# A change to a kernel

A Trainium2 kernel in raw Bass. Each change is traced through the code before it is run; then its result is given, and at the end why.

## The inputs

From the reference program:

~~~python
kernel_name = 'mk_xattn_ffn_d1_seqx_r2_393e41'
_drawn_inputs = setup_inputs
def setup_inputs(seed: int=0):
    np.random.seed(seed)
    _w = jnp.asarray
    def _rec_inputs():
        import jax
        import jax.numpy as jnp
        _rk = jax.random.key(seed)
        x = -0.0003929 + 0.9999 * jax.random.normal(jax.random.fold_in(_rk, 1), (32, 512, 512), jnp.float32)
        _lenS = 512 - jax.random.randint(jax.random.fold_in(_rk, 7), (32,), 0, max(1, 512 // 4) + 1, jnp.int32)
        _lenS2 = 512 - jax.random.randint(jax.random.fold_in(_rk, 8), (32,), 0, max(1, 512 // 4) + 1, jnp.int32)
        _ctx_1024P = jax.random.normal(jax.random.fold_in(_rk, 11), (32, 16, 512), jnp.float32)
        _ctx_1024c = jax.random.dirichlet(jax.random.fold_in(_rk, 511), 0.3 * jnp.ones((16,), jnp.float32), (32, 512))
        _ctx_1024t = jnp.einsum('bsk,bkd->bsd', _ctx_1024c, _ctx_1024P)
        _ctx_1024t = _ctx_1024t * jax.lax.rsqrt(jnp.mean(jnp.square(_ctx_1024t)) + 1e-12) * 0.953939
        ctx_1024 = -1.52775e-05 + 0.999936 * (_ctx_1024t + 0.3 * jax.random.normal(jax.random.fold_in(_rk, 611), (32, 512, 512), jnp.float32))
        return (x, ctx_1024)
    x, ctx_1024 = _rec_inputs()
    def _L0_xattn_setup():
        import jax, jax.numpy as jnp
        import numpy as np
        DIM = 512
        key = jax.random.key(seed)
        k1, k2, k3, k4 = jax.random.split(key, 4)
        decoder_states = jax.random.normal(k1, (32, 256, DIM), dtype=jnp.float32)
        encoder_states = jax.random.normal(k2, (32, 512, DIM), dtype=jnp.float32)
        bound = 1.0 / np.sqrt(2 * DIM)
        mlp_weight = jax.random.uniform(k3, (1, 2 * DIM), minval=-bound, maxval=bound, dtype=jnp.float32)
        mlp_bias = jax.random.uniform(k4, (1,), minval=-bound, maxval=bound, dtype=jnp.float32)
        return {'decoder_states': decoder_states, 'encoder_states': encoder_states, 'step': 0, 'mlp_weight': mlp_weight, 'mlp_bias': mlp_bias}
    _L0_xattn_all = _L0_xattn_setup()
    _L0_xattn_in = {k: v for k, v in _L0_xattn_all.items() if k in ('mlp_weight', 'mlp_bias')}
    del _L0_xattn_all
    def _L0_ffn_setup():
        import jax, jax.numpy as jnp
        import numpy as np
        B, S, H, E = (2, 4096, 512, 8)
        SCALE = 0.5
        key = jax.random.key(seed)
        k1, k2 = jax.random.split(key)
        x = jax.random.normal(k1, (B, S, H), dtype=jnp.float32)
        gate_w = jax.random.normal(k2, (E, H), dtype=jnp.float32) * 0.02
        coeff = SCALE * (1.0 + 0.05 * jnp.arange(E, dtype=jnp.float32))
        expert_w = coeff[:, None, None] * jnp.eye(H, dtype=jnp.float32)
        return {'x': x, 'gate_w': gate_w, 'expert_w': expert_w}
    _L0_ffn_all = _L0_ffn_setup()
    _L0_ffn_in = {k: v for k, v in _L0_ffn_all.items() if k in ('gate_w', 'expert_w')}
    del _L0_ffn_all
    return {'x': x, 'ctx_1024': ctx_1024, 'L0_xattn_mlp_weight': _L0_xattn_in['mlp_weight'], 'L0_xattn_mlp_bias': _L0_xattn_in['mlp_bias'], 'L0_ffn_gate_w': _L0_ffn_in['gate_w'], 'L0_ffn_expert_w': _L0_ffn_in['expert_w']}
def setup_inputs(seed=0):
    import zlib
    import numpy as np
    out = dict(_drawn_inputs(seed))
    spreads = {}
    factors = {}
    for name, (base, spread) in spreads.items():
        noise = np.random.default_rng([zlib.crc32(name.encode()), seed]).standard_normal(out[name].shape)
        drawn = base * np.exp(spread * noise) if base else spread * noise
        out[name] = jnp.asarray(drawn.astype(out[name].dtype))
    for name, factor in factors.items():
        out[name] = (out[name] * factor).astype(out[name].dtype)
    return out
~~~

## The kernel

This version passes the check below. Parts that the changes do not touch are left out, as marked.

~~~python
import concourse.bass as bass
from concourse import mybir
from contextlib import ExitStack
import numpy as np
FP32 = mybir.dt.float32
FP16 = mybir.dt.float16
BF16 = mybir.dt.bfloat16
I32 = mybir.dt.int32
U32 = mybir.dt.uint32
ALU = mybir.AluOpType
ACT = mybir.ActivationFunctionType
AX = mybir.AxisListType
P = 128
B, S, H, E = 32, 512, 512, 8
N = B * S
HC = H // P
TS = 8
STEP_TOKENS = TS * P
NS = N // STEP_TOKENS
NG = (N + E * (P - 1)) // P // TS + 1
QUEUE = N + P
DUMMY = E * QUEUE
ENTRIES = DUMMY + TS * P
# ... lines 24 to 28 left out
def constants():
# ... lines 30 to 49 left out
    at, cols, out = 0, {}, []
    for name, a in parts.items():
        a = np.broadcast_to(np.asarray(a, np.float32), (P, np.asarray(a).shape[1]))
        cols[name] = (at, at + a.shape[1])
        at += a.shape[1]
        out.append(a)
    return np.ascontiguousarray(np.concatenate(out, 1)), cols
ROUTE = ["scores_copied", "enc_copied", "stat_diff", "stat_sum", "enc_hi", "enc_rest", "enc_mid",
         "enc_parts", "enc_rows0", "enc_rows1", "stat_diff2", "var4", "scores", "best", "is_best",
         "key", "best_key", "onehot", "rstd", "d_scaled", "enc_table", "payload_d", "payload",
         "next_ids", "rank", "rank_own", "counts", "entry_f", "entry"]
PICK = ["full_i", "full", "avail", "prefix_terms", "prefix", "passed", "start0", "expert_f", "start1",
        "chosen", "start_terms", "start_f", "entry", "expert", "taken", "done", "scale_terms", "scale"]
STATS = ["rstd", "ln_scale", "ln_bias", "base_scale", "base_bias"]
KEEP = ["ids_out", "ids_mix"]
def build(nc, x, ctx, mlp_weight, mlp_bias, gate_w, expert_w, const, cols, out):
    x_rows = x.rearrange("b s h -> (b s) h")
    out_rows = out.rearrange("b s h -> (b s) h")
    queue = nc.dram_tensor("queue", [ENTRIES, 2], I32, kind="Internal").ap()
    with ExitStack() as stack:
        def sb(name, shape, dt):
            return stack.enter_context(nc.sbuf_tensor(name, shape, dt))
        def pb(name, shape, dt):
            return stack.enter_context(nc.psum_tensor(name, shape, dt))
        def sem(name):
            return stack.enter_context(nc.semaphore(name))
        cst = sb("cst", [P, const.shape[1]], FP32)
        def table(name):
            return cst[:, cols[name][0]:cols[name][1]]
# ... lines 79 to 82 left out
        w_hi = sb("w_hi", [P, E, HC * H], FP16)
        w_lo = sb("w_lo", [P, E, HC * H], FP16)
# ... lines 85 to 90 left out
        w_max = sb("w_max", [P, E], FP32)
# ... lines 92 to 94 left out
        w_scale = sb("w_scale", [P, E], I32)
        w_unscale = sb("w_unscale", [P, E], I32)
# ... lines 97 to 126 left out
        entry = sb("entry", [P, TS], U32)
# ... lines 128 to 132 left out
        done = sb("done", [P, E], FP32)
# ... lines 134 to 137 left out
        chosen = sb("chosen", [P, TS, E], FP32)
        start0 = sb("start0", [P, E], FP32)
        start1 = sb("start1", [P, E], FP32)
        start_t = sb("start_t", [P, TS, E], FP32)
        start_f = sb("start_f", [P, TS], FP32)
        taken = sb("taken", [P, E], FP32)
        scale_t = sb("scale_t", [P, TS, E], FP32)
        pick_entry = sb("pick_entry", [P, NG * TS], I32)
        pick_expert = sb("pick_expert", [P, NG * TS], I32)
        pick_scale = sb("pick_scale", [P, NG * TS], FP32)
        meta = sb("meta", [P, TS, 2], I32)
# ... lines 149 to 151 left out
        x_got = sb("x_got", [P, TS, H], FP32)
        x1 = sb("x1", [P, TS, H], FP32)
# ... lines 154 to 162 left out
        ids_mix = sb("ids_mix", [P, TS], U32)
        ids_out = sb("ids_out", [P, TS], U32)
        ln2 = sb("ln2", [P, 2, H], FP32)
        hiT = sb("hiT", [P, 2, HC * P], FP16)
# ... lines 167 to 172 stand in the diff
        ps_route = pb("ps_route", [P, 512], FP32)
        ps_bcast = pb("ps_bcast", [P, H], FP32)
        ps_lnT = pb("ps_lnT", [P, HC * P], FP32)
        ps_mm = pb("ps_mm", [P, 2, H], FP32)
# ... lines 177 to 182 left out
        small_in = sem("small_in")
        gate_in = sem("gate_in")
        queue_fill = sem("queue_fill")
        queue_filled = sem("queue_filled")
        tables_set = sem("tables_set")
        rows_clear = sem("rows_clear")
        gate_chain = sem("gate_chain")
        gate_T = sem("gate_T")
        w_in = [sem(f"w_in{k}") for k in range(2)]
        w_maxed = sem("w_maxed")
        w_allmax = sem("w_allmax")
        w_chain = sem("w_chain")
        w_T = sem("w_T")
        w_hi_set = sem("w_hi_set")
        w_lo_set = sem("w_lo_set")
        got_clear = sem("got_clear")
# ... lines 199 to 205 left out
        route = sem("route")
# ... lines 207 to 209 left out
        std1_set = sem("std1_set")
        queued = sem("queued")
        pool_waited = sem("pool_waited")
        sp_waited = sem("sp_waited")
        pick = sem("pick")
        meta_in = [sem(f"meta_in{j}") for j in range(TS)]
        got = [sem(f"got{j}") for j in range(TS)]
        keep = sem("keep")
        batch_set = sem("batch_set")
        oh_set = sem("oh_set")
        oh_T = sem("oh_T")
        oh_T_copied = sem("oh_T_copied")
        enc_bcast = sem("enc_bcast")
        x1_set = sem("x1_set")
# ... lines 224 to 234 left out
        stored = [sem(f"stored{k}") for k in range(4)]
        def route_at(s, name):
            return s * len(ROUTE) + (ROUTE.index(name) + 1)
        def pick_at(g, name):
            return g * len(PICK) + (PICK.index(name) + 1)
        def half_at(chain, g, h, name):
# ... lines 241 to 246 stand in the diff
            return not isinstance(k, int) or k > 0
        block = stack.enter_context(nc.Block())
        @block.sync
        def _(sp):
            sp.dma_start(cst[:, :], const).then_inc(const_in, 16)
            sp.wait_ge(rows_clear, 1)
# ... lines 253 to 260 left out
            def alone(semaphore, value):
                sp.wait_ge(semaphore, value)
                sp.sem_inc(sp_waited, 1)
            def load_half(s, h):
                if later(s):
                    alone(x_T, tile_no(s - 1, 4 * h + 4))
                    alone(x_stats, tile_no(s - 1, 4 * h + 4))
                    alone(ctx_dotted, tile_no(s - 1, 4 * h + 4))
                src = 2 * s + h
                for dst, dram, arrived in ((x_in, x, x_loaded[h]), (c_in, ctx, c_loaded[h])):
# ... lines 271 to 304 stand in the diff
                step(t)
            for t in range(NS - 1, NG + 4):
                step(t)
            for k in range(4):
                sp.wait_ge(stored[k], 16 * (NG * TS // 4))
        @block.gpsimd
# ... lines 311 to 328 stand in the diff
                                        bounds_check=ENTRIES - 1, oob_is_err=False).then_inc(queued, 16)
            def gather(g, j):
                if later(g):
                    plain(tile_no(g - 1, j + 1), x1_set)
                plain(16 * (g + 1), meta_in[j])
                pool.indirect_dma_start(x_got[:, j, :], None, x_rows,
                                        bass.IndirectOffsetOnAxis(ap=meta[:, j, 0:1].bitcast(U32), axis=0),
                                        bounds_check=N - 1, oob_is_err=False).then_inc(got[j], 16)
            def scatter(g, j):
                plain(half_at(KEEP, g + 1, j // 4, "ids_out"), keep)
                plain(tile_no(g, j + 1), res_set)
# ... lines 340 to 359 stand in the diff
            with pool.Fori(5, NS) as t:
                step(t)
            for t in range(NS, NG + 4):
                step(t)
            scatter(NG - 1, 7)
# ... lines 365 to 376 stand in the diff
                    act.wait_ge(stats, half_at(STATS, g - 1, h, "rstd"))
                nc.scalar.activation(x1_std[:, 4 * h:4 * h + 4], x1_ss[:, 4 * h:4 * h + 4], ACT.Sqrt,
                                     bias=eps[:, :], scale=1.0 / H).then_inc(std2_set, 1)
            def std_x(s):
                act.wait_ge(route, route_at(s, "var4"))
                nc.scalar.activation(st_std[:, :], st_var4[:, :], ACT.Sqrt, bias=eps[:, :],
                                     scale=0.25).then_inc(std1_set, 1)
# ... lines 384 to 389 left out
            def square(g, j):
                n = tile_no(g, j)
                act.wait_ge(nmean_set, n + 1)
                if later(g):
                    act.wait_ge(std2_set, 2 * (g - 1) + j // 4 + 1)
                if j >= 1 or later(g):
                    act.wait_ge(squared, n)
                nc.scalar.activation(junk_a[:, :], x1[:, j, :], ACT.Square, bias=x1_nmean[:, j:j + 1],
                                     accum_out=x1_ss[:, j:j + 1]).then_inc(squared, 1)
            def high(g, j):
                n = tile_no(g, j)
                act.wait_ge(ln_T, n + 1)
                if j >= 2 or later(g):
                    act.wait_ge(multiplied, n - 1)
                nc.scalar.activation(hiT[:, j % 2, :], ps_lnT[:, :], ACT.Copy).then_inc(hi_set, 1)
            def make_base(g, j):
                n = tile_no(g, j)
                act.wait_ge(stats, half_at(STATS, g, j // 4, "base_bias"))
                if j >= 4 or later(g):
                    act.wait_ge(res_set, n - 3)
                nc.scalar.activation(base[:, j % 4, :], x1[:, j, :], ACT.Identity,
                                     bias=base_bias[:, j:j + 1], scale=base_scale[:, j:j + 1])\
                  .then_inc(base_set, 1)
            def normalise(g, j):
                n = tile_no(g, j)
                act.wait_ge(stats, half_at(STATS, g, j // 4, "base_bias"))
                if j >= 2 or later(g):
                    act.wait_ge(ln_T, n - 1)
                nc.scalar.activation(ln2[:, j % 2, :], x1[:, j, :], ACT.Identity,
                                     bias=ln_bias[:, j:j + 1], scale=ln_scale[:, j:j + 1])\
                  .then_inc(ln2_set, 1)
            def copy_ohT(g, h):
                act.wait_ge(oh_T, 2 * g + h + 1)
                if later(g):
                    act.wait_ge(enc_bcast, tile_no(g - 1, 4 * h + 4))
                nc.scalar.activation(ohT[:, 4 * h:4 * h + 4, :], ps_ohT[:, :, :], ACT.Copy)\
# ... lines 426 to 451 stand in the diff
                step(t)
            for t in range(NS, NG + 4):
                step(t)
        @block.tensor
        def _(pe):
            pe.wait_ge(const_in, 16)
            ident = table("ident")
            pe.wait_ge(gate_chain, 3)
# ... lines 460 to 478 stand in the diff
                if j >= 1 or later(g):
                    pe.wait_ge(lo_set, n)
                for c in range(HC):
                    last = nc.tensor.transpose(ps_lnT[:, c * P:(c + 1) * P],
                                               ln2[:, j % 2, c * P:(c + 1) * P], ident)
                last.then_inc(ln_T, 1)
            def spread_enc(g, j):
                n = tile_no(g, j)
                if j % 4 == 0:
# ... lines 488 to 495 stand in the diff
            def transpose_x(s, j):
                n = tile_no(s, j)
# ... lines 498 to 501 left out
                for c in range(HC):
                    last = nc.tensor.transpose(ps_xT[:, c * P:(c + 1) * P],
                                               x_in[:, j, c * P:(c + 1) * P], ident)
                last.then_inc(x_T, 1)
            def score(s, j):
# ... lines 507 to 510 left out
                for c in range(HC):
                    last = nc.tensor.matmul(ps_sc[:, j, :], xT[:, j % 2, c * P:(c + 1) * P], gates[:, c, :],
                                            start=(c == 0), stop=(c == HC - 1))
                last.then_inc(scored, 1)
            def score_enc(s):
                pe.wait_ge(route, route_at(s, "enc_rows1"))
                for b in range(2):
                    for c in range(HC):
                        last = nc.tensor.matmul(ps_es[:, b, :],
                                                enc_now[:, 4 * b + c:4 * b + c + 1].to_broadcast([P, P]),
                                                gates[:, c, 0:E], start=(c == 0), stop=(c == HC - 1))
# ... lines 522 to 528 stand in the diff
                    for b in range(2):
                        last = nc.tensor.matmul(ps_enc[:, c * P:(c + 1) * P],
                                                enc_lhs[:, 4 * b + c, :, :].rearrange("p k b -> p (k b)"),
                                                ident_b[:, :], start=(b == 0), stop=(b == 1))
                last.then_inc(enc_rowed, 1)
            def rank_tokens(s):
                pe.wait_ge(route, route_at(s, "onehot"))
                for k in range(TS + 1):
                    last = nc.tensor.matmul(ps_rank.rearrange("p t e -> p (t e)"),
# ... lines 538 to 540 left out
                last.then_inc(ranked, 1)
            def transpose_onehot(g, h):
# ... lines 543 to 550 stand in the diff
            def multiply(g, j):
                n = tile_no(g, j)
                pe.wait_ge(hi_set, n + 1)
                pe.wait_ge(lo_set, n + 1)
                if j >= 2 or later(g):
                    pe.wait_ge(res_set, n - 1)
                if j == 0:
                    pe.wait_ge(pick, pick_at(g, "expert"))
                pe.wait_ge(tables_set, 1)
                e = pe.value_load(pick_expert[0:1, bass.ds(n, 1)], min_val=0, max_val=E - 1)
                k = 0
                for c in range(HC):
                    at = slice(c * H, (c + 1) * H)
                    xs = slice(c * P, (c + 1) * P)
                    for lhs, w in ((hiT, w_hi), (hiT, w_lo), (loT, w_hi)):
                        last = nc.tensor.matmul(ps_mm[:, j % 2, :], lhs[:, j % 2, xs],
                                                w[:, bass.ds(e, 1), at].rearrange("p a h -> p (a h)"),
                                                start=(k == 0), stop=(k == 3 * HC - 1))
                        k += 1
# ... lines 570 to 586 stand in the diff
                        enc_to_rows(t - 1)
                    if i == 3 and on(t - 1, NS):
# ... lines 589 to 594 stand in the diff
                step(t)
            with pe.Fori(5, NS) as t:
                step(t)
            for t in range(NS, NG + 4):
                step(t)
        @block.vector
        def _(dve):
            tt, ts, cp = nc.vector.tensor_tensor, nc.vector.tensor_scalar, nc.vector.tensor_copy
            stt, reduce = nc.vector.scalar_tensor_tensor, nc.vector.tensor_reduce
# ... lines 604 to 619 left out
            reduce(g_sum[:, :], g_rows[:, :], AX.X, ALU.add).then_inc(gate_chain, 1)
            dve.wait_ge(gate_chain, 1)
            ts(g_sum[:, :], g_sum[:, :], -1.0 / H, None, ALU.mult).then_inc(gate_chain, 1)
            dve.wait_ge(gate_chain, 2)
            ts(g_rows[:, :], g_rows[:, :], g_sum[:, :], None, ALU.add).then_inc(gate_chain, 1)
# ... lines 625 to 635 stand in the diff
                    .then_inc(w_chain, 1)
                dve.wait_ge(w_chain, 6 * e + 1)
# ... lines 638 to 656 stand in the diff
                if gap == 0:
                    dve.wait_ge(scored, tile_no(s, TS))
                    cp(sc[:, :, :], ps_sc).then_inc(route, 1)
                    dve.wait_ge(ctx_dotted, tile_no(s, TS))
# ... lines 661 to 709 left out
            def route_slot2(s, gap):
# ... lines 711 to 717 left out
                if gap == 2:
# ... lines 719 to 721 left out
                    tt(onehot, key[:, :, :], best_key[:, :].unsqueeze(2).to_broadcast([P, TS, E]),
                       ALU.is_equal).then_inc(route, 1)
                if gap == 3:
                    dve.wait_ge(std1_set, s + 1)
                    nc.vector.reciprocal(st_rstd[:, :], st_std[:, :]).then_inc(route, 1)
                if gap == 4:
                    routed(s, "rstd")
# ... lines 729 to 736 stand in the diff
                    routed(s, "d_scaled")
                    if later(s):
                        dve.wait_ge(queued, 16 * TS * s)
                    ts(payload[:, :, 1].bitcast(FP32), st_d[:, :], bias[:, :], None, ALU.add).then_inc(route, 1)
                    cp(payload[:, :, 0], next_ids[:, :]).then_inc(route, 1)
# ... lines 742 to 757 left out
            def picked(g, name):
                dve.wait_ge(pick, pick_at(g, name))
            def spread(ap):
                return ap.unsqueeze(1).to_broadcast([P, TS, E])
# ... lines 762 to 794 left out
            def pick_slot5(g, gap):
                here = bass.ds(tile_no(g, 0), TS)
                if gap == 0:
# ... lines 798 to 800 left out
                    tt(pick_entry[:, here], start_f[:, :], table("pick_entry"), ALU.add).then_inc(pick, 1)
                if gap == 1:
                    ts(pick_expert[:, here], expert_f[:, :], float(E - 1), None, ALU.min).then_inc(pick, 1)
                    reduce(taken[:, :], chosen[:, :, :].rearrange("p i e -> p e i"), AX.X, ALU.add)\
                        .then_inc(pick, 1)
                if gap == 2:
                    picked(g, "taken")
                    tt(done[:, :], done[:, :], taken[:, :], ALU.add).then_inc(pick, 1)
                    tt(scale_t[:, :, :], chosen[:, :, :], spread(w_unscale[:, :].bitcast(FP32)), ALU.mult)\
                        .then_inc(pick, 1)
                if gap == 3:
                    picked(g, "scale_terms")
                    reduce(pick_scale[:, here], scale_t[:, :, :], AX.X, ALU.add).then_inc(pick, 1)
            def stats_done(g, h, name):
                dve.wait_ge(stats, half_at(STATS, g, h, name))
            def x1_stats(g, h):
                at = slice(4 * h, 4 * h + 4)
                dve.wait_ge(std2_set, 2 * g + h + 1)
                nc.vector.reciprocal(x1_rstd[:, at], x1_std[:, at]).then_inc(stats, 1)
                if later(g):
                    dve.wait_ge(base_set, tile_no(g - 1, 4 * h + 4))
                    dve.wait_ge(ln2_set, tile_no(g - 1, 4 * h + 4))
                stats_done(g, h, "rstd")
                ts(ln_scale[:, at], x1_rstd[:, at], float(1 << LN_SHIFT), None, ALU.mult).then_inc(stats, 1)
                stt(ln_bias[:, at], x1_nmean[:, at], float(1 << LN_SHIFT), x1_rstd[:, at], ALU.mult, ALU.mult)\
# ... lines 826 to 832 stand in the diff
                        dve.wait_ge(stored[k], 16 * (2 * (g - 2) + h + 1))
# ... lines 834 to 844 stand in the diff
                at = slice(4 * h, 4 * h + 4)
                ts(batch_no[:, at], meta[:, at, 0], S.bit_length() - 1, None, ALU.logical_shift_right)\
                    .then_inc(batch_set, 1)
                dve.wait_ge(batch_set, 2 * g + h + 1)
                if h or later(g):
                    dve.wait_ge(oh_T, 2 * g + h)
                tt(oh[:, :, :], table("batch_of_col").unsqueeze(1).to_broadcast([P, 4, P]),
                   batch_no[:, at].unsqueeze(2).to_broadcast([P, 4, P]), ALU.is_equal).then_inc(oh_set, 1)
            def mix(g, j):
                n = tile_no(g, j)
                dve.wait_ge(enc_bcast, n + 1)
                dve.wait_ge(got[j], 16 * (g + 1))
                if later(g):
                    dve.wait_ge(base_set, tile_no(g - 1, j + 1))
                    dve.wait_ge(ln2_set, tile_no(g - 1, j + 1))
                    dve.wait_ge(squared, tile_no(g - 1, j + 1))
                stt(x1[:, j, :], x_got[:, j, :], meta[:, j, 1:2].bitcast(FP32), ps_bcast[:, :],
                    ALU.add, ALU.add, accum_out=x1_sum[:, j:j + 1]).then_inc(x1_set, 1)
            def negative_mean(g, j):
                dve.wait_ge(x1_set, tile_no(g, j) + 1)
                ts(x1_nmean[:, j:j + 1], x1_sum[:, j:j + 1], -1.0 / H, None, ALU.mult).then_inc(nmean_set, 1)
            def low(g, j):
                n = tile_no(g, j)
                dve.wait_ge(hi_set, n + 1)
                if j >= 2 or later(g):
                    dve.wait_ge(multiplied, n - 1)
                tt(loT[:, j % 2, :], ps_lnT[:, :], hiT[:, j % 2, :], ALU.subtract).then_inc(lo_set, 1)
            def finish(g, j):
                n = tile_no(g, j)
                dve.wait_ge(multiplied, n + 1)
                dve.wait_ge(base_set, n + 1)
                if j == 0:
                    dve.wait_ge(pick, pick_at(g, "scale"))
                if j >= 4 or later(g):
                    dve.wait_ge(stored[j % 4], 16 * (2 * g + j // 4))
                stt(res[:, j % 4, :], ps_mm[:, j % 2, :], pick_scale[:, bass.ds(n, 1)], base[:, j % 4, :],
                    ALU.mult, ALU.add).then_inc(res_set, 1)
            def dot_ctx(s, j):
                if j % 4 == 0:
                    dve.wait_ge(c_loaded[j // 4], 16 * (s + 1))
                if later(s):
                    dve.wait_ge(route, route_at(s - 1, "enc_copied"))
                stt(c_in[:, j, :], c_in[:, j, :], 1.0, w_enc[:, :], ALU.mult, ALU.mult,
                    accum_out=enc_col[:, j:j + 1]).then_inc(ctx_dotted, 1)
            def halves_stats(s, j):
                if j % 4 == 0:
                    dve.wait_ge(x_loaded[j // 4], 16 * (s + 1))
# ... lines 892 to 900 stand in the diff
                            (route_slot0, route_slot1, route_slot2, route_slot3)[i](t - 1, gap)
                    if on(t - 2, NG):
                        if i == 4:
                            pick_slot4(t - 2, gap, isinstance(t, int) and t >= NS)
                        if i == 5:
# ... lines 906 to 934 stand in the diff
                step(t)
            for t in range(NS, NG + 4):
                step(t)
            finish(NG - 1, TS - 1)
# ... lines 939 to 955 left out
~~~

## The check

Each version is built for the chip and then run in the instruction-level simulator with its race detector on. The run must end, and the outputs must be finite and agree with the reference within bounds. A version can fail by a data race, a semaphore race, a deadlock, NaN or inf, wrong values, a read of memory that it has not written, or a refusal by the build. The simulator fills memory that was never written with NaN and refuses most reads of bytes that still belong to an earlier tile.

## Change 1, to the kernel above

~~~diff
--- before.py
+++ after.py
@@ -167,6 +167,7 @@
         loT = sb("loT", [P, 2, HC * P], FP16)
         base = sb("base", [P, 4, H], FP32)
         res = sb("res", [P, 4, H], FP32)
+        w_stage = (base, res)
         ps_xT = pb("ps_xT", [P, HC * P], FP32)
         ps_scores = pb("ps_scores", [P, 512], FP32)
         ps_rows = pb("ps_rows", [P, 512], FP32)
@@ -241,6 +242,14 @@
             return (2 * g + h) * len(chain) + (chain.index(name) + 1)
         def tile_no(g, j):
             return g * TS + j
+        def mixed(t, i):
+            return t - 3 + (i - 2) // TS, (i - 2) % TS
+        def ahead(t, i, k):
+            return t - 4 + (i + k) // TS, (i + k) % TS
+        def prepared(t, i):
+            if isinstance(t, int) and t < E // 2 and i >= 4:
+                return [(2 * t + (i - 4) // 2, 2 * (i % 2) + k) for k in range(2)]
+            return []
         def on(k, count):
             return not isinstance(k, int) or 0 <= k < count
         def later(k):
@@ -271,34 +280,41 @@
                     sp.dma_start(dst[:, 4 * h:4 * h + 4, :],
                                  dram[bass.ds(src, 1), :, :].rearrange("a (j p) h -> p (a j) h", p=P))\
                       .then_inc(arrived, 16)
+            def load_weights(e):
+                if e >= 2:
+                    alone(w_lo_set, HC * (e - 1))
+                sp.dma_start(w_stage[e % 2][:, :, :], expert_w[e].rearrange("(c p) h -> p c h", p=P))\
+                  .then_inc(w_in[e % 2], 16)
+            def read_meta(g, j):
+                if later(g):
+                    alone(x1_set, tile_no(g - 1, j + 1))
+                    alone(keep, half_at(KEEP, g - 1, j // 4, "ids_mix"))
+                    alone(batch_set, 2 * (g - 1) + j // 4 + 1)
+                    alone(got[j], 16 * g)
+                at = sp.value_load(pick_entry[0:1, bass.ds(tile_no(g, j), 1)], min_val=0, max_val=ENTRIES - P)
+                sp.dma_start(meta[:, j, :], queue[bass.ds(at, P), :]).then_inc(meta_in[j], 16)
             for h in range(2):
                 load_half(0, h)
-            for e in range(E):
-                if e >= 2:
-                    alone(w_lo_set, HC * (e - 1))
-                if e == 1:
-                    alone(queue_filled, 16)
-                stage = (x_got, x1)[e % 2]
-                sp.dma_start(stage[:, 0:HC, :], expert_w[e].rearrange("(c p) h -> p c h", p=P))\
-                  .then_inc(w_in[e % 2], 16)
+                load_weights(h)
             def step(t):
                 s, g = t, t - 2
                 if on(s + 1, NS):
                     load_half(s + 1, 0)
+                if isinstance(t, int) and 2 * t + 2 < E:
+                    load_weights(2 * t + 2)
                 if on(g, NG):
                     alone(pick, pick_at(g, "entry"))
                     routed = g + 1 if not isinstance(g, int) else min(g + 1, NS - 1)
                     alone(queued, 16 * TS * (routed + 1))
-                    for j in range(TS):
-                        if later(g):
-                            alone(x1_set, tile_no(g - 1, j + 1))
-                            alone(keep, half_at(KEEP, g - 1, j // 4, "ids_mix"))
-                            alone(got[j], 16 * g)
-                        at = sp.value_load(pick_entry[0:1, bass.ds(tile_no(g, j), 1)],
-                                           min_val=0, max_val=ENTRIES - P)
-                        sp.dma_start(meta[:, j, :], queue[bass.ds(at, P), :]).then_inc(meta_in[j], 16)
+                    for j in range(6):
+                        read_meta(g, j)
                 if on(s + 1, NS):
                     load_half(s + 1, 1)
+                if isinstance(t, int) and 2 * t + 3 < E:
+                    load_weights(2 * t + 3)
+                if on(g, NG):
+                    for j in range(6, TS):
+                        read_meta(g, j)
             for t in range(5):
                 step(t)
             with sp.Fori(5, NS - 1) as t:
@@ -311,18 +327,18 @@
         def _(pool):
             nc.gpsimd.memset(x1[:, :, :].rearrange("p t h -> p (t h)").bitcast(I32)[:, 0:2 * ENTRIES // P],
                              NO_TOKEN).then_inc(queue_fill, 1)
-            for e in range(E):
+            nc.gpsimd.memset(x_got[:, :, :], 0.0).then_inc(got_clear, 1)
+            pool.wait_ge(got_clear, 1)
+            def widest(e):
                 pool.wait_ge(w_maxed, e + 1)
                 nc.gpsimd.partition_all_reduce(w_amax[:, e:e + 1], w_max[:, e:e + 1], P,
                                                bass.bass_isa.ReduceOp.absmax).then_inc(w_allmax, 1)
-            pool.wait_ge(w_lo_set, HC * (E - 1))
-            nc.gpsimd.memset(x_got[:, :, :], 0.0).then_inc(got_clear, 1)
-            pool.wait_ge(got_clear, 1)
-            pool.wait_ge(queue_filled, 16)
             def plain(value, semaphore):
                 pool.wait_ge(semaphore, value)
                 pool.sem_inc(pool_waited, 1)
             def enqueue(s, j):
+                if isinstance(s, int) and s == 0 and j == 0:
+                    pool.wait_ge(queue_filled, 16)
                 plain(route_at(s, "entry"), route)
                 pool.indirect_dma_start(queue, bass.IndirectOffsetOnAxis(ap=entry[:, j:j + 1], axis=0),
                                         payload[:, j, :], None,
@@ -340,20 +356,21 @@
                 pool.indirect_dma_start(out_rows, bass.IndirectOffsetOnAxis(ap=ids_out[:, j:j + 1], axis=0),
                                         res[:, j % 4, :], None,
                                         bounds_check=N - 1, oob_is_err=False).then_inc(stored[j % 4], 16)
-            gathers = {5: (0, 1, 2), 6: (3, 4), 7: (5, 6)}
+            gathers = {7: (0, 1, 2), 8: (3, 4), 9: (5,), 10: (6,), 11: (7,)}
             def step(t):
                 for i in range(TS):
-                    if i == 0 and on(t - 3, NG):
-                        gather(t - 3, 7)
-                    if i == 0 and on(t - 5, NG):
-                        scatter(t - 5, 7)
-                    if i > 0 and on(t - 4, NG):
-                        scatter(t - 4, i - 1)
-                    if i == 4 and on(t - 1, NS):
-                        for j in range(TS):
+                    for j in gathers.get(i + TS, ()):
+                        if on(t - 3, NG):
+                            gather(t - 3, j)
+                    if on(ahead(t, i, -1)[0], NG):
+                        scatter(*ahead(t, i, -1))
+                    if isinstance(t, int) and t < E // 2 and i in (2, 4):
+                        widest(2 * t + (i - 2) // 2)
+                    if i in (4, 5) and on(t - 1, NS):
+                        for j in range(4 * (i - 4), 4 * (i - 4) + 4):
                             enqueue(t - 1, j)
-                    if on(t - 2, NG):
-                        for j in gathers.get(i, ()):
+                    for j in gathers.get(i, ()):
+                        if on(t - 2, NG):
                             gather(t - 2, j)
             for t in range(5):
                 step(t)
@@ -365,12 +382,11 @@
         @block.scalar
         def _(act):
             act.wait_ge(tables_set, 1)
-            for e in range(E):
-                for c in range(HC):
-                    act.wait_ge(w_T, HC * e + c + 1)
-                    act.wait_ge(w_chain, 6 * (e + 1))
-                    nc.scalar.activation(w_hi[:, e, c * H:(c + 1) * H], ps_mm[:, c % 2, :], ACT.Copy,
-                                         scale=w_scale[:, e:e + 1].bitcast(FP32)).then_inc(w_hi_set, 1)
+            def split_high(e, c):
+                act.wait_ge(w_T, HC * e + c + 1)
+                act.wait_ge(w_chain, 6 * (e + 1))
+                nc.scalar.activation(w_hi[:, e, c * H:(c + 1) * H], ps_mm[:, c % 2, :], ACT.Copy,
+                                     scale=w_scale[:, e:e + 1].bitcast(FP32)).then_inc(w_hi_set, 1)
             def std_x1(g, h):
                 act.wait_ge(squared, tile_no(g, 4 * h + 4))
                 if later(g):
@@ -426,26 +442,26 @@
                   .then_inc(oh_T_copied, 1)
             def step(t):
                 for i in range(TS):
-                    if i == 0 and on(t - 4, NG):
+                    if i == 2 and on(t - 4, NG):
                         std_x1(t - 4, 1)
-                    if i == 4 and on(t - 3, NG):
+                    if i == 6 and on(t - 3, NG):
                         std_x1(t - 3, 0)
-                    if on(t - 4 + (i + 1) // TS, NG):
-                        high(t - 4 + (i + 1) // TS, (i + 1) % TS)
+                    if on(ahead(t, i, 1)[0], NG):
+                        high(*ahead(t, i, 1))
                     if on(t, NS):
                         copy_xT(t, i)
-                    if i == 1 and on(t - 3, NG):
-                        copy_ohT(t - 3, 1)
-                    if i == 7 and on(t - 2, NG):
-                        copy_ohT(t - 2, 0)
+                    if i in (1, 4) and on(t - 3, NG):
+                        copy_ohT(t - 3, i // 4)
                     if i == 2 and on(t - 1, NS):
                         std_x(t - 1)
-                    if on(t - 4 + (i + 1) // TS, NG):
-                        make_base(t - 4 + (i + 1) // TS, (i + 1) % TS)
-                    if on(t - 4 + (i + 2) // TS, NG):
-                        normalise(t - 4 + (i + 2) // TS, (i + 2) % TS)
-                    if on(t - 3, NG):
-                        square(t - 3, i)
+                    if on(ahead(t, i, 1)[0], NG):
+                        make_base(*ahead(t, i, 1))
+                    if on(ahead(t, i, 2)[0], NG):
+                        normalise(*ahead(t, i, 2))
+                    if on(mixed(t, i)[0], NG):
+                        square(*mixed(t, i))
+                    for e, c in prepared(t, i):
+                        split_high(e, c)
             for t in range(5):
                 step(t)
             with act.Fori(5, NS) as t:
@@ -460,19 +476,16 @@
             for c in range(HC):
                 last = nc.tensor.transpose(ps_lnT[:, c * P:(c + 1) * P], g_rows[:, c * P:(c + 1) * P], ident)
             last.then_inc(gate_T, 1)
-            for e in range(E):
-                stage = (x_got, x1)[e % 2]
+            pe.wait_ge(gate_chain, 4)
+            def transpose_weights(e, c):
+                n = HC * e + c
                 pe.wait_ge(w_in[e % 2], 16 * (e // 2 + 1))
-                for c in range(HC):
-                    n = HC * e + c
-                    if n >= 2:
-                        pe.wait_ge(w_lo_set, n - 1)
-                    for f in range(HC):
-                        last = nc.tensor.transpose(ps_mm[:, c % 2, f * P:(f + 1) * P],
-                                                   stage[:, f, c * P:(c + 1) * P], ident)
-                    last.then_inc(w_T, 1)
-            pe.wait_ge(gate_chain, 4)
-            pe.wait_ge(tables_set, 1)
+                if n >= 2:
+                    pe.wait_ge(w_lo_set, n - 1)
+                for f in range(HC):
+                    last = nc.tensor.transpose(ps_mm[:, c % 2, f * P:(f + 1) * P],
+                                               w_stage[e % 2][:, f, c * P:(c + 1) * P], ident)
+                last.then_inc(w_T, 1)
             def transpose_ln(g, j):
                 n = tile_no(g, j)
                 pe.wait_ge(ln2_set, n + 1)
@@ -488,8 +501,8 @@
                     pe.wait_ge(oh_T_copied, 2 * g + j // 4 + 1)
                 if j >= 1 or later(g):
                     pe.wait_ge(x1_set, n)
-                if j in (0, 3):
-                    rows = g + 1 + j // 3
+                if j in (0, 1):
+                    rows = g + 1 + j
                     pe.wait_ge(route, route_at(min(rows, NS - 1) if isinstance(g, int) else rows, "enc_table"))
                 nc.tensor.matmul(ps_bcast[:, :], ohT[:, j, :], enc_tab[:, :], start=True, stop=True)\
                   .then_inc(enc_bcast, 1)
@@ -522,7 +535,7 @@
                 last.then_inc(enc_scored, 1)
             def enc_to_rows(s):
                 if on(s - 2, NG):
-                    pe.wait_ge(oh_T_copied, 2 * (s - 2) + 2)
+                    pe.wait_ge(oh_T_copied, 2 * (s - 2) + 1)
                 if later(s):
                     pe.wait_ge(route, route_at(s - 1, "enc_table"))
                 for c in range(HC):
@@ -543,8 +556,8 @@
                 pe.wait_ge(oh_set, 2 * g + h + 1)
                 if h or later(g):
                     pe.wait_ge(oh_T_copied, 2 * g + h)
-                if h == 0 and on(g + 1, NS):
-                    pe.wait_ge(route, route_at(g + 1, "enc_table"))
+                if h == 1 and on(g + 2, NS):
+                    pe.wait_ge(route, route_at(g + 2, "enc_table"))
                 for k in range(4):
                     last = nc.tensor.transpose(ps_ohT[:, k, :], oh[:, k, :], ident_b[:, :])
                 last.then_inc(oh_T, 1)
@@ -570,17 +583,14 @@
                 last.then_inc(multiplied, 1)
             def step(t):
                 for i in range(TS):
-                    g, j = t - 4 + (i + 1) // TS, (i + 1) % TS
-                    if on(g, NG):
-                        transpose_ln(g, j)
-                    if on(t - 3, NG):
-                        spread_enc(t - 3, i)
+                    if on(ahead(t, i, 1)[0], NG):
+                        transpose_ln(*ahead(t, i, 1))
+                    if on(mixed(t, i)[0], NG):
+                        spread_enc(*mixed(t, i))
                     if on(t, NS):
                         transpose_x(t, i)
-                    if i == 1 and on(t - 3, NG):
-                        transpose_onehot(t - 3, 1)
-                    if i == 7 and on(t - 2, NG):
-                        transpose_onehot(t - 2, 0)
+                    if i in (1, 4) and on(t - 3, NG):
+                        transpose_onehot(t - 3, i // 4)
                     if i == 1 and on(t - 1, NS):
                         score_enc(t - 1)
                     if i == 2 and on(t - 1, NS):
@@ -589,6 +599,8 @@
                         rank_tokens(t - 1)
                     if on(t - 4, NG):
                         multiply(t - 4, i)
+                    for e, c in prepared(t, i):
+                        transpose_weights(e, c)
                     if on(t, NS):
                         score(t, i)
             for t in range(5):
@@ -625,11 +637,11 @@
             dve.wait_ge(gate_T, 1)
             cp(gates[:, :, :], ps_lnT[:, :].rearrange("p (c k) -> p c k", c=HC)[:, :, 0:E + 1])\
                 .then_inc(gate_chain, 1)
-            for e in range(E):
-                stage = (x_got, x1)[e % 2]
+            dve.wait_ge(small_in, 32)
+            def weights_scale(e):
                 col = slice(e, e + 1)
                 dve.wait_ge(w_in[e % 2], 16 * (e // 2 + 1))
-                reduce(w_max[:, col], stage[:, 0:HC, :], AX.XY, ALU.max, apply_absolute_value=True)\
+                reduce(w_max[:, col], w_stage[e % 2][:, :, :], AX.XY, ALU.max, apply_absolute_value=True)\
                     .then_inc(w_maxed, 1)
                 dve.wait_ge(w_allmax, e + 1)
                 ts(w_exp[:, col], w_amax[:, col].bitcast(I32), 23, None, ALU.logical_shift_right)\
@@ -638,19 +650,18 @@
                 ts(w_exp[:, col], w_exp[:, col], W_TOP + LN_SHIFT + 1, None, ALU.max).then_inc(w_chain, 1)
                 dve.wait_ge(w_chain, 6 * e + 2)
                 ts(w_exp2[:, col], w_exp[:, col], -1.0, W_TOP + 254.0, ALU.mult, ALU.add).then_inc(w_chain, 1)
+                dve.wait_ge(w_chain, 6 * e + 3)
                 ts(w_exp[:, col], w_exp[:, col], float(W_TOP + LN_SHIFT), None, ALU.subtract)\
                     .then_inc(w_chain, 1)
                 dve.wait_ge(w_chain, 6 * e + 4)
                 ts(w_scale[:, col], w_exp2[:, col], 23, None, ALU.logical_shift_left).then_inc(w_chain, 1)
                 ts(w_unscale[:, col], w_exp[:, col], 23, None, ALU.logical_shift_left).then_inc(w_chain, 1)
-                dve.wait_ge(w_chain, 6 * e + 6)
-                for c in range(HC):
-                    at = slice(c * H, (c + 1) * H)
-                    dve.wait_ge(w_hi_set, HC * e + c + 1)
-                    stt(w_lo[:, e, at], ps_mm[:, c % 2, :], w_scale[:, col].bitcast(FP32), w_hi[:, e, at],
-                        ALU.mult, ALU.subtract).then_inc(w_lo_set, 1)
-            dve.wait_ge(got_clear, 1)
-            dve.wait_ge(small_in, 32)
+            def split_low(e, c):
+                at = slice(c * H, (c + 1) * H)
+                dve.wait_ge(w_chain, 6 * (e + 1))
+                dve.wait_ge(w_hi_set, HC * e + c + 1)
+                stt(w_lo[:, e, at], ps_mm[:, c % 2, :], w_scale[:, e:e + 1].bitcast(FP32), w_hi[:, e, at],
+                    ALU.mult, ALU.subtract).then_inc(w_lo_set, 1)
             def routed(s, *names):
                 dve.wait_ge(route, max(route_at(0, name) for name in names) + s * len(ROUTE))
             def route_slot0(s, gap):
@@ -729,8 +740,8 @@
                     tt(st_d[:, :], sc[:, :, E], st_rstd[:, :], ALU.mult).then_inc(route, 1)
                 if gap == 5:
                     dve.wait_ge(enc_rowed, s + 1)
-                    if on(s - 2, NG) and later(s - 1):
-                        dve.wait_ge(enc_bcast, tile_no(s - 2, 3))
+                    if on(s - 2, NG):
+                        dve.wait_ge(enc_bcast, tile_no(s - 2, 1))
                     tt(enc_tab[:, :], enc_tab[:, :], ps_enc[:, :], ALU.add).then_inc(route, 1)
             def route_slot3(s, gap):
                 if gap == 0:
@@ -826,7 +837,7 @@
                     .then_inc(stats, 1)
                 ts(base_scale[:, at], x1_rstd[:, at], 1.0, None, ALU.add).then_inc(stats, 1)
                 tt(base_bias[:, at], x1_nmean[:, at], x1_rstd[:, at], ALU.mult).then_inc(stats, 1)
-            def keep_ids(g, h):
+            def keep_for_scatter(g, h):
                 at = slice(4 * h, 4 * h + 4)
                 if on(g - 2, NG):
                     for k in range(4):
@@ -834,11 +845,12 @@
                 if later(g):
                     dve.wait_ge(keep, half_at(KEEP, g - 1, h, "ids_mix"))
                 cp(ids_out[:, at], ids_mix[:, at]).then_inc(keep, 1 if on(g, NG) else 2)
-                if on(g, NG):
-                    for k in range(4):
-                        dve.wait_ge(meta_in[4 * h + k], 16 * (g + 1))
-                    dve.wait_ge(keep, half_at(KEEP, g, h, "ids_out"))
-                    cp(ids_mix[:, at], meta[:, at, 0].bitcast(U32)).then_inc(keep, 1)
+            def keep_from_meta(g, h):
+                at = slice(4 * h, 4 * h + 4)
+                for k in range(4):
+                    dve.wait_ge(meta_in[4 * h + k], 16 * (g + 1))
+                dve.wait_ge(keep, half_at(KEEP, g, h, "ids_out"))
+                cp(ids_mix[:, at], meta[:, at, 0].bitcast(U32)).then_inc(keep, 1)
             def onehot_batches(g, h):
                 for k in range(4):
                     dve.wait_ge(meta_in[4 * h + k], 16 * (g + 1))
@@ -892,9 +904,9 @@
                 nc.vector.bn_stats(bn[:, j, :], x_in[:, j, :]).then_inc(x_stats, 1)
             def step(t):
                 def between(i, gap):
-                    if gap == 0 and i == 0 and on(t - 4, NG):
+                    if gap == 1 and i == 2 and on(t - 4, NG):
                         x1_stats(t - 4, 1)
-                    if gap == 0 and i == 5 and on(t - 3, NG):
+                    if gap == 1 and i == 6 and on(t - 3, NG):
                         x1_stats(t - 3, 0)
                     if on(t - 1, NS):
                         if i < 4:
@@ -906,29 +918,32 @@
                             pick_slot5(t - 2, gap)
                 for i in range(TS):
                     if i in (0, 4) and on(t - 3, NG + 1):
-                        keep_ids(t - 3, i // 4)
-                    if i == 1 and on(t - 3, NG):
-                        onehot_batches(t - 3, 1)
-                    if i == 7 and on(t - 2, NG):
-                        onehot_batches(t - 2, 0)
+                        keep_for_scatter(t - 3, i // 4)
+                    if i in (1, 4) and on(t - 3, NG):
+                        keep_from_meta(t - 3, i // 4)
+                        onehot_batches(t - 3, i // 4)
+                    if isinstance(t, int) and t < E // 2 and i in (2, 4):
+                        weights_scale(2 * t + (i - 2) // 2)
                     between(i, 0)
-                    if on(t - 4 + (i - 1) // TS, NG):
-                        finish(t - 4 + (i - 1) // TS, (i - 1) % TS)
+                    if on(ahead(t, i, -1)[0], NG):
+                        finish(*ahead(t, i, -1))
                     between(i, 1)
-                    if on(t - 3, NG):
-                        mix(t - 3, i)
+                    if on(mixed(t, i)[0], NG):
+                        mix(*mixed(t, i))
                     between(i, 2)
                     if on(t, NS):
                         dot_ctx(t, i)
                     between(i, 3)
-                    if on(t - 3, NG):
-                        negative_mean(t - 3, i)
-                    if on(t - 4 + (i + 1) // TS, NG):
-                        low(t - 4 + (i + 1) // TS, (i + 1) % TS)
+                    if on(mixed(t, i)[0], NG):
+                        negative_mean(*mixed(t, i))
+                    if on(ahead(t, i, 1)[0], NG):
+                        low(*ahead(t, i, 1))
                     between(i, 4)
                     if on(t, NS):
                         halves_stats(t, i)
                     between(i, 5)
+                    for e, c in prepared(t, i):
+                        split_low(e, c)
             for t in range(5):
                 step(t)
             with dve.Fori(5, NS) as t:
~~~

### Trace

1. Diff, in order.
- w_stage = (base, res): weights staged in base (even e) and res (odd e), no longer x_got/x1.
- New helpers: mixed, ahead and prepared, where prepared spreads expert work over t=0..3, i=4..7.
- SP: load_weights(2t+2)/(2t+3) per step; read_meta split into 0..5 and 6..7, with an added batch_set wait.
- Pool: widest moved into steps at i=2,4; queue_filled wait moved to enqueue(0,0); new gather table; enqueue over i=4,5.
- ACT: split_high moved into steps; std_x1, copy_ohT, square re-timed.
- PE: transpose_weights moved into steps (ps_mm); tables_set wait removed there; enc_table and oh_T_copied waits shifted.
- DVE: weights_scale/split_low in steps; a w_chain wait added; got_clear wait removed; keep_ids split; mix delayed two slots.

2. Staging shapes. base and res are [P, 4, H] FP32 and HC = 4, so `w_stage[e % 2][:, :, :]` fits the `(c p) h -> p c h` load. Reload of e=2 waits `alone(w_lo_set, HC * (e - 1))` = 4; split_low(0,3) waited w_hi_set, which waited w_T, so the PE reads of base are over. The DVE reduce precedes through w_maxed, w_allmax and w_chain.

3. Does make_base(0,0) overwrite base early? It runs at t=3, i=7. ACT's split_high(6,3) at t=3, i=5 waited w_T 28 and w_chain 42, closing both readers. finish(0,0) writes res at t=4, i=1, after DVE's own split_low(7,3) waited w_hi_set 32.

4. x1 as the source of the queue fill: mix(0,0) needs got[0], behind meta_in, queued, and enqueue's `pool.wait_ge(queue_filled, 16)`. Ordered. The x_got memset is waited on by Pool before any gather, and mix waits for got, so DVE's lost got_clear wait is covered.

5. SP progress. Step 2: load_weights(6) waits w_lo_set 20 (e=4, t=2, i=5); then queued 256, from Pool at t=2, i=4,5; load_weights(7) waits 24 (t=2, i=7); then metas 6,7. weights_scale(6) at t=3, i=2 finds its load. In a middle trip, read_meta(g,6) waits mix(g-1,6) at t=g+3, i=0, and keep_from_meta(g,1) needs it only at i=4. No cycle appears.

6. Keep order per trip is ids_out 0, ids_mix 0, ids_out 1, ids_mix 1 (i=0,1,4,4), matching half_at; at g=NG the increment is 2. scatter(g-1,4) at i=5 follows ids_out half 1 at i=4. Consistent.

7. enc/onehot. enc_to_rows(s) at t=s+1, i=2 waits oh_T_copied 2(s-2)+1, made at i=1. transpose_onehot(g,1) at i=4 waits enc_table(g+2), made at i=2. Is transpose_onehot(0,0) unordered with the enc_table(1) read? oh_set 1 follows meta_in[0], behind SP's wait on queued 256, behind Pool's route wait for entry of s=1, which counts past enc_table of s=1. That closes it. spread_enc(g,0) at i=2 waits enc_table(g+1); the next table write waits `tile_no(s - 2, 1)`. Tile 1 waits for that write. Ordered.

8. tables_set on PE: who sets it is left out, so no finding rests there; multiply keeps its own wait.

9. ps_mm at the hand-over. The removed prologue had all split_low work ahead, in DVE order, of any low(). prepared(3,7) now gives (7,2) and (7,3). On PE, n=30 waits w_lo_set 29 and n=31 waits `pe.wait_ge(w_lo_set, n - 1)` = 30. split_low(7,2) raises the count to 31 and split_low(7,3) to 32. split_high and split_low read ps_mm[:, c % 2, :]: bank 0 for c=2, bank 1 for c=3.

10. What does multiply(0,0), at t=4, i=0, wait for before writing ps_mm[:, 0, :]? hi_set 1, lo_set 1, pick "expert", tables_set. The res_set wait is skipped: `if j >= 2 or later(g)` is false. On ACT at t=3, i=7, high(0,0) comes first, and `for e, c in prepared(t, i): split_high(e, c)` comes last. On DVE at t=3, i=7, low(0,0) follows between(i, 3); split_low(7,2) comes after between(i, 5). So both counts can be met before either reader of (7,2) starts.

11. Could another PE wait cover it? At t=4, i=0: transpose_ln(0,1) wants ln2_set 2 (normalise(0,1), ACT t=3, i=7, before split_high) and lo_set 1. spread_enc(0,6) wants x1_set 6, from mix(0,5), DVE t=3, i=7, also before split_low. transpose_x's and score's waits are left out. Yet the ACT work they need, copy_xT(3,7), precedes split_high(7,2), and x_in for s=4 half 0 needs only tiles of t=3 through i=3. No printed line makes PE wait for w_lo_set 31 or 32.

12. Consequence: the fp32 matmul with start=True writes bank 0 while ACT and DVE may still read the transposed expert-7 chunk 2 there. The Trainium skill's PSUM page says a TensorE write against a ScalarE or VectorE read on one bank and quadrant must be guarded by a semaphore. multiply(0,1) repeats this in bank 1 with chunk 3: it waits lo_set 2, and low(0,1) at DVE t=4, i=0 does follow split_low(7,3), so j=1 is covered. Only j=0 is exposed. The same gap leaves w_hi and w_lo of expert 7, chunks 2 and 3, readable by multiply(0,0) before they are written, should its expert be 7.

13. Remaining pieces. The x1_stats order (i=2 half 1, i=6 half 0) agrees with std2_set and stats counting. The split w_scale wait `w_chain >= 6 * (e + 1)` covers split_low. Gathers at i=7 and the next 0..3 precede mix at i=j+2. These hold.

14. Weighing: deadlock, counting and staging hold. The unguarded hand-over of ps_mm bank 0 from split_high/split_low(7,2) to multiply(0,0) is a missing ordering on every schedule, independent of data. Stale weight values would need expert 7 or an actual overlap. The forecast is a data race reported on ps_mm at the start of t=4.

Verdict before the run: it fails with a data race (chance of passing: 7 in 100).

### Result

The version read memory that it had not written, or went out of bounds.

~~~text
RuntimeError: Attempt to read data for sbuf tensor w_unscale (id: 24) accessed memory that's partially uninitialized
~~~

## Trying a fix

The message names `w_unscale` (id 24): a read found some of its bytes unwritten. `pick_slot5(0, 2)`, at t=2, i=5, multiplies `chosen` by all E columns. The change runs `weights_scale(2 * t + (i - 2) // 2)` only at i=2 and 4, so columns 6 and 7 appear at t=3. Group 1's read, at t=3, i=5, comes after `weights_scale(7)`.

A fill would give wrong scales, so group 0's last two `pick` steps must follow `weights_scale(7)` and `w_chain` 48, before group 1 likely replaces `chosen`. `finish(0, 0)` needs them at t=4.

The same early use of expert data is the hand-over of steps 10 to 12: `multiply(0, 0)` must wait for `w_lo_set` 32.

~~~diff
--- before.py
+++ after.py
@@ -568,4 +568,6 @@
                 if j >= 2 or later(g):
                     pe.wait_ge(res_set, n - 1)
+                if j == 0 and not later(g):
+                    pe.wait_ge(w_lo_set, HC * E)
                 if j == 0:
                     pe.wait_ge(pick, pick_at(g, "expert"))
@@ -804,4 +806,11 @@
                     picked(g, "chosen")
                     tt(start_t[:, :, :], chosen[:, :, :], spread(start1[:, :]), ALU.mult).then_inc(pick, 1)
+            def pick_scale_terms(g):
+                tt(scale_t[:, :, :], chosen[:, :, :], spread(w_unscale[:, :].bitcast(FP32)), ALU.mult)\
+                    .then_inc(pick, 1)
+            def pick_scale_sum(g):
+                picked(g, "scale_terms")
+                reduce(pick_scale[:, bass.ds(tile_no(g, 0), TS)], scale_t[:, :, :], AX.X, ALU.add)\
+                    .then_inc(pick, 1)
             def pick_slot5(g, gap):
                 here = bass.ds(tile_no(g, 0), TS)
@@ -818,9 +827,8 @@
                     picked(g, "taken")
                     tt(done[:, :], done[:, :], taken[:, :], ALU.add).then_inc(pick, 1)
-                    tt(scale_t[:, :, :], chosen[:, :, :], spread(w_unscale[:, :].bitcast(FP32)), ALU.mult)\
-                        .then_inc(pick, 1)
-                if gap == 3:
-                    picked(g, "scale_terms")
-                    reduce(pick_scale[:, here], scale_t[:, :, :], AX.X, ALU.add).then_inc(pick, 1)
+                    if later(g):
+                        pick_scale_terms(g)
+                if gap == 3 and later(g):
+                    pick_scale_sum(g)
             def stats_done(g, h, name):
                 dve.wait_ge(stats, half_at(STATS, g, h, name))
@@ -925,4 +933,8 @@
                     if isinstance(t, int) and t < E // 2 and i in (2, 4):
                         weights_scale(2 * t + (i - 2) // 2)
+                        if t == E // 2 - 1 and i == 4:
+                            dve.wait_ge(w_chain, 6 * E)
+                            pick_scale_terms(0)
+                            pick_scale_sum(0)
                     between(i, 0)
                     if on(ahead(t, i, -1)[0], NG):
~~~

Group 0's scales now follow all eight columns, and its two increments still precede every `pick` increment of group 1, so the counts hold. The `w_chain` wait covers group 1 too. PE's wait for `w_lo_set` 32 needs only work of t=3, so no cycle appears. The main risks are a left-out wait or overwrite of `chosen` before t=3, i=4, and another re-timed access whose ordering rests on left-out lines. Chance of passing: 77 in 100.

The patched version passed the check.

The run confirms that ordering group 0's product after `weights_scale(7)` removes the refused read; the patched version was not run on a chip. The need for the `multiply` wait is not proven: no run tested it alone, and the waits of `transpose_x` and `score` are left out. That `chosen` survives until t=3, i=4 was a guess at left-out lines. "A fill would give wrong scales" holds only if group 0 picks expert 6 or 7. The patch cures the fault, giving up group 0's scales at t=2.

## Why change 1 failed

The rule comes from the checker: most reads of never-written memory are refused, this one among them, and a whole-table read touches every column, chosen or not. Before the change, the DVE prologue `for e in range(E)` had written all eight columns before any step.

A chip would multiply whatever bytes lay there. Harm follows if group 0 picks expert 6 or 7, or if the stale bits are NaN or inf; neither is settled by the printed lines.

The trace in hindsight. The failure lies in a place no step visited: the `scale_t` line of `pick_slot5`, unchanged by the diff. Step 13 checked the split-out writer only for `w_scale`: "The split w_scale wait `w_chain >= 6 * (e + 1)` covers split_low". The neighbouring output, `w_unscale`, was never followed to its readers. Setting `2 * t + (i - 2) // 2` at t = 2, i = 4, which gives e = 5, against that read would have shown it.

Steps 9 to 12 reported a ps_mm race, which the first run stopped too early to test. The printed waits do leave `multiply(0, 0)` unordered with `split_low(7, 2)`. The patched version adds `pe.wait_ge(w_lo_set, HC * E)` at exactly that place, so it does not have this gap; its pass does not show that the race would have been reported.

Step 12 contradicts itself on bank 1: it says the exposure repeats there, then shows that `lo_set` covers j = 1. The second statement is right. Step 12 also calls the product an fp32 matmul: `hiT`, `loT`, `w_hi` and `w_lo` are FP16, and only the output `ps_mm` is FP32. Step 14's forecast of a race report at the start of t = 4 was wrong, because the refused read at t = 2 ends the run first.

To carry over. When a prologue that fills a table column by column is spread over loop steps, list every reader of each table it writes, unchanged ones included, and check that each reader's first read is ordered after the writes of all the columns it touches, which for a whole-table read means the step that writes the last column.
